# A change to a kernel

A Trainium2 kernel in raw Bass. Each change is traced through the code before it is run; then its result is given, and at the end why.

## The inputs

From the reference program:

~~~python
kernel_name = 'mk_perceiver_d1_seqx_r8_f64f98'
~~~

The reference program's inputs, by name, type and shape:

~~~text
x: float32 [1, 64, 256]
ctx_2048: float32 [1, 6272, 256]
itok_BxS_0_1023: int32 [1, 64]
L0_xattn_W_kvc: float32 [256, 64]
L0_xattn_W_dq: float32 [256, 96]
L0_xattn_W_uq: float32 [96, 2048]
L0_xattn_W_qr: float32 [96, 1024]
L0_xattn_W_uk: float32 [64, 2048]
L0_xattn_W_kr: float32 [64, 64]
L0_xattn_W_uv: float32 [64, 2048]
L0_xattn_W_o: float32 [2048, 256]
L0_attn_Wq: float32 [128, 256]
L0_attn_Wk: float32 [128, 256]
L0_attn_Wkg1: float32 [16, 256]
L0_attn_Wkg2: float32 [128, 16]
L0_attn_bkg2: float32 [128]
L0_attn_Wv: float32 [256, 256]
L0_attn_Wg: float32 [256, 256]
L0_attn_bg: float32 [256]
L0_attn_Wo: float32 [256, 256]
L0_ffn_router_w: float32 [256, 8]
L0_ffn_router_b: float32 [8]
L0_ffn_expert_w: float32 [8, 256, 256]
L0_ffn_expert_b: float32 [8, 256]
L0_ffn_proj_w: float32 [256, 256]
L0_ffn_proj_b: float32 [256]
L0_ffn_norm_w: float32 [256]
~~~

## The kernel

This version passes the check below. Parts that the changes do not touch are left out, as marked.

~~~python
from contextlib import ExitStack
import numpy as np
import concourse.bass as bass
from concourse import mybir
F32 = mybir.dt.float32
BF16 = mybir.dt.bfloat16
I32 = mybir.dt.int32
U32 = mybir.dt.uint32
ALU = mybir.AluOpType
ACT = mybir.ActivationFunctionType
AX = mybir.AxisListType
RADD = bass.bass_isa.ReduceOp.add
P = 128
T = 64
D = 256
DC = D // P
LK = 6272
H = 16
HP = H // 2
HD = 128
KVC, QC, R = 64, 96, 64
HALF = R // 2
LOOKBACK = 8
WIN = LOOKBACK + 1
# ... lines 25 to 29 left out
QPC = 8
NCH = T // QPC
KPC = QPC * WIN
NEG = -1e30
SHIFT = 1000.0
# ... lines 35 to 40 stand in the diff
GLA_EPS = 1e-5
E = 8
EH = E // 2
HPIECES = [[(0, D, 6)], [(0, D, 7)], [(0, D, 0)], [(0, P, 1), (P, D, 4)]]
RMS_EPS = 1e-6
SEG = dict(key=NG, row=T, koff=NG, moff=WIN)
C1 = dict(ident=P, dq=DC * QC)
C2 = dict(kvct=P, kr=R, block=KPC, cosq=NG * HALF, sinq=NG * HALF, headsum=H, twice=T, iota=E,
          kvc=DC * KVC)
# ... lines 50 to 56 stand in the diff
    at = 0
    for n, w in parts.items():
        if n == name:
# ... lines 60 to 66 stand in the diff
        def sb(name, cols, dt=F32, rows=P):
            return ctx.enter_context(nc.sbuf_tensor(name, [rows, *cols], dt))
        def sem(name):
            return ctx.enter_context(nc.semaphore(name))
# ... lines 71 to 76 stand in the diff
        uqk = sb("uqk", [H, QC + KVC])
        aq = sb("aq", [H, KVC])
        qr = sb("qr", [H * R])
        uv = sb("uv", [H, KVC])
        wo = sb("wo", [H, D])
        gla = sb("gla", [DC, width(GLA)])
        kg2 = sb("kg2", [P + 1])
        rows = sb("rows", [width(ROWS)])
        router = sb("router", [DC, E])
# ... lines 86 to 94 stand in the diff
        def c1_(name):
            a, b = place(C1, name)
            return c1[:, a:b]
        def c2_(name):
            a, b = place(C2, name)
            return c2[:, a:b]
        def gla_(kc, name):
            a, b = place(GLA, name)
            return gla[:, kc, a:b]
        def rows_(name, n=T):
            a, b = place(ROWS, name)
            return rows[0:n, a:b]
        ident = c1_("ident")
# ... lines 108 to 129 left out
        eps5, eps6, one = consts[:, 0:1], consts[:, 1:2], consts[:, 2:3]
# ... lines 131 to 134 left out
        xn1 = sb("xn1", [D])
        xn1t = sb("xn1t", [DC * T])
        qct = sb("qct", [T])
# ... lines 138 to 148 left out
        vals = sb("vals", [NCH, KVC])
        s = sb("s", [NCH, KPC])
        nmax = sb("nmax", [NCH])
        p = sb("p", [NCH, KPC])
        psums = sb("psums", [NCH])
        rsum = sb("rsum", [NCH])
        pt = sb("pt", [NCH, P])
# ... lines 156 to 162 stand in the diff
        lnv2 = sb("lnv2", [T + 1])
        rstd2 = sb("rstd2", [T + 1])
        kg1 = sb("kg1", [T])
        az = sb("az", [T])
        minz = sb("minz", [T])
        ez = sb("ez", [T])
        lz = sb("lz", [T])
        logsig = sb("logsig", [T])
# ... lines 171 to 190 stand in the diff
        xm3t = sb("xm3t", [DC, T])
        xsq3 = sb("xsq3", [DC, T])
        lnv3 = sb("lnv3", [1])
# ... lines 194 to 200 left out
        gap = sb("gap", [1])
        tgap = sb("tgap", [1])
# ... lines 203 to 209 left out
        comb = qstate[:].rearrange("p (e v) t -> p e (v t)", e=EH)
        combt = sb("combt", [DC * T])
        y = sb("y", [D])
        ysq = sb("ysq", [D])
        yss = sb("yss", [1])
        ylnv = sb("ylnv", [1])
        yr = sb("yr", [1])
# ... lines 217 to 223 stand in the diff
        landed_wo = [sem(f"landed_wo{i}") for i in range(WO_PARTS)]
# ... lines 225 to 239 stand in the diff
        mean_step = sem("mean_step")
        act_step = sem("act_step")
        dve_step = sem("dve_step")
        def stepper(eng, step_sem):
            count = [0]
            def after(ins):
                count[0] += 1
                ins.then_inc(step_sem, 1)
                eng.wait_ge(step_sem, count[0])
# ... lines 249 to 251 left out
        def _(sp):
            def load(dst, src, signal):
                sp.dma_start(dst, src).then_inc(signal, 16)
# ... lines 255 to 262 left out
            sp.wait_ge(landed["c2"], 16)
            load(qr[0:QC, :], qr_in, landed["qr"])
            sp.wait_ge(landed_uqk[1], 16)
            load(uv[:].rearrange("p h n -> p (h n)"), uv_in, landed["uv"])
            n = H * D // WO_PARTS
            for i in range(WO_PARTS):
                load(wo[:].rearrange("p h n -> p (h n)")[:, i * n:(i + 1) * n],
# ... lines 270 to 276 stand in the diff
                     expert_b_in[g:g + 1, :].broadcast_to([T, EH * D]), landed["expert_b"])
            for kc in range(DC):
                load(expert[:, kc].rearrange("p e n -> p (e n)"),
                     expert_in[:, kc * E * D:(kc + 1) * E * D], landed_expert[kc])
            load(proj[:].rearrange("p c n -> p (c n)"), proj_in, landed["proj"])
            sp.wait_ge(done["fin"], 1)
            sp.dma_start(out, fin[0:T, :]).then_inc(landed["out"], 16)
            sp.wait_ge(landed["out"], 16)
        @block.gpsimd
        def _(pool):
# ... lines 287 to 295 left out
            with pool.If(some_outside > 0):
# ... lines 297 to 299 left out
                with pool.Fori(0, MTURN) as turn:
                    pool.dma_start(wide[:], rows_by_turn[:, bass.ds(turn * MROW, MROW), 0:D]
                                   ).then_inc(landed["wide"], 16)
                    pool.wait_ge(landed["wide"], turn * 16 + 16)
                    pool.tensor_tensor(sums[:], sums[:], wide[:], ALU.add).then_inc(done["sums"], 1)
# ... lines 305 to 308 left out
                for g in range(NG):
                    pool.wait_ge(landed_key[g], 16)
                    mean_after(pool.tensor_scalar(share[:], total[:], outside[:, g:g + 1], 1.0 / LK,
                                             ALU.mult, ALU.mult))
                    mean_after(pool.tensor_scalar(keys[:, g, 0:D], keys[:, g, 0:D],
                                             inside[:, g:g + 1], None, ALU.mult))
# ... lines 315 to 324 stand in the diff
            act.dma_start(x[0:T, :], x_in).then_inc(landed["x"], 16)
            act.preload_act_table_set("natural_log_exp_and_others")
            act.wait_ge(done["consts"], 3)
            act.wait_ge(done["mv1"], 1)
            after(act.activation(lnv[0:T, :], mv[0:T, 1:2], ACT.Ln, bias=eps5[0:T, :]))
            act.activation(rstd[0:T, :], lnv[0:T, :], ACT.Exp, scale=-0.5).then_inc(
                done["rstd1"], 1)
            act.wait_ge(done["xn1t_ps"], 1)
            act.copy(xn1t[:], bank[0][:, 0:P]).then_inc(done["xn1t"], 1)
            act.wait_ge(done["qct_ps"], 1)
            act.copy(qct[0:QC, :], bank[0][0:QC, P:P + T]).then_inc(done["qct"], 1)
            act.wait_ge(done["aq_ps"], 1)
            act.copy(aq[0:QC, 0:HP, :], bank[1][0:QC, :].rearrange("p (h c) -> p h c", c=KVC)).then_inc(done["aq"], 1)
# ... lines 338 to 346 left out
            act.copy(kv[:, 0:4].rearrange("p g s c -> p (g s c)"), bank[1][:]).then_inc(done["kv"], 1)
            act.wait_ge(done["kv"], 1)
            act.copy(kr_[:, 0:4, 0:KVC], kv[:, 0:4, 0, :]).then_inc(done["kr_c"], 1)
            act.wait_ge(done["kv_ps"], 2)
            act.copy(kv[:, 4].rearrange("p s c -> p (s c)"), bank[2][:, 0:P]).then_inc(done["kv"], 1)
            act.wait_ge(done["kv"], 2)
            act.copy(kr_[:, 4, 0:KVC], kv[:, 4, 0, :]).then_inc(done["kr_c"], 1)
            act.wait_ge(done["qt_ps"], 1)
            act.copy(qt[:, :, 0:HP, :].rearrange("p c h q -> p h c q"),
                     bank[6][:].rearrange("p (h c q) -> p h c q", h=HP, q=QPC)).then_inc(done["qt"], 1)
            act.wait_ge(done["kt_ps"], 2)
            act.copy(kt[:, 512:640], bank[4][:, 0:P]).then_inc(done["kt"], 1)
            act.wait_ge(done["vals_ps"], 1)
            act.copy(vals[0:KPC], bank[5][0:KPC, :].rearrange("p (c v) -> p c v", v=KVC)).then_inc(
                done["vals"], 1)
            for c in range(NCH // 2):
                act.wait_ge(done["nmax"], 1)
                act.activation(p[:, c, :], s[:, c, :], ACT.Exp, bias=nmax[:, c:c + 1],
                               accum_out=psums[:, c:c + 1]).then_inc(done["exp"], 1)
            act.wait_ge(done["s_less_max"], 1)
            act.activation(p[:, NCH // 2:, :], s[:, NCH // 2:, :], ACT.Exp).then_inc(done["exp"], 1)
            for i in range(HP // 2):
# ... lines 369 to 383 stand in the diff
                done["az"], 1)
            act.wait_ge(done["az"], 1)
            after(act.activation(ez[:], az[:], ACT.Exp, scale=-1.0))
            act.activation(lz[:], ez[:], ACT.Ln, bias=one).then_inc(done["lz"], 1)
            act.wait_ge(done["logsig"], 1)
            for j in range(2):
                act.activation(gates[:, 8 * j:8 * j + 8, 1:T],
                               logsig[:, 1:T].unsqueeze(1).broadcast_to([P, 8, T - 1]), ACT.Exp,
# ... lines 392 to 420 stand in the diff
                    n += 1
                    act.wait_ge(done["h"], n)
                    act.activation(hs[:, e, a:b], h[:, e, a:b], ACT.Silu).then_inc(done["hs"], 1)
# ... lines 424 to 426 left out
            after(act.activation(ylnv[0:T, :], yss[0:T, :], ACT.Ln, bias=eps6[0:T, :],
                                 scale=1.0 / D))
            act.activation(yr[0:T, :], ylnv[0:T, :], ACT.Exp, scale=-0.5).then_inc(done["yr"], 1)
        @block.tensor
        def _(pe):
            def transpose_tokens(src, psum, signal):
                for kc in range(DC):
                    mm = pe.transpose(psum[:, kc * T:(kc + 1) * T],
                                      src[0:T, kc * P:(kc + 1) * P], ident[0:T, 0:T])
                mm.then_inc(signal, 1)
            def keep_clock(n, psum):
                for _ in range(n):
                    pe.matmul(psum[:], idle[:, 0:P], idle[:], start=True, stop=True)
            pe.wait_ge(done["idle"], 1)
            keep_clock(DUMMIES["xn1"], bank[7])
# ... lines 442 to 448 stand in the diff
                               xn1t[:, kc * T:(kc + 1) * T], start=kc == 0, stop=kc == DC - 1)
# ... lines 450 to 457 stand in the diff
                                   uqk[:, hh, 0:QC], uqk[:, hh, QC:], start=True, stop=True)
                mm.then_inc(done["aq_ps"], 1)
            def transpose_keys(g):
                pe.wait_ge(landed_key[g], 16)
                for kc in range(DC):
                    at = g % 2 * 256 + kc * P
# ... lines 464 to 476 left out
            pe.wait_ge(landed["c2"], 16)
            pe.wait_ge(done["qct"], 1)
            for kc in range(DC):
                half = slice(kc * KVC, (kc + 1) * KVC)
                pe.matmul(bank[5 * kc][:, 256:256 + R], c2_("kvct")[half, :], c2_("kr")[half, :],
                          start=True, stop=True).then_inc(done["wkk_ps"], 1)
# ... lines 483 to 488 left out
            pe.wait_ge(done["wkk"], 2)
            transpose_keys(4)
            pe.wait_ge(landed["qr"], 16)
# ... lines 492 to 510 left out
            for c in range(NCH):
# ... lines 512 to 514 left out
                if c % 4 == 3:
                    mm.then_inc(done["s_ps"], 1)
            for c in range(NCH):
                mm = pe.transpose(bank[5][0:KPC, c * KVC:(c + 1) * KVC],
# ... lines 519 to 555 stand in the diff
                                   start=kc == 0, stop=kc == DC - 1)
                mm.then_inc(signal, 1)
            def mean_by_token(psum, src):
                for half in range(2):
                    for kc in range(DC):
                        mm = pe.matmul(psum[half * T:(half + 1) * T, :], src[:, kc, :],
                                       over_d[:, 0:1], start=kc == 0, stop=kc == DC - 1)
# ... lines 563 to 578 stand in the diff
                                   start=kc == 0, stop=kc == DC - 1)
# ... lines 580 to 598 stand in the diff
            pe.wait_ge(done["kg1"], 1)
# ... lines 600 to 630 stand in the diff
                                   gla_(kc, "o")[:, n * P:(n + 1) * P],
                                   ogt[:, kc * T:(kc + 1) * T],
                                   start=kc == 0, stop=kc == DC - 1)
            mm.then_inc(done["y2_ps"], 1)
            keep_clock(DUMMIES["x2t"], bank[5])
            pe.wait_ge(done["x2t"], 1)
            mean_of(bank[2], x2t, done["mean3_ps"])
            keep_clock(DUMMIES["xm3t"], bank[5])
            pe.wait_ge(done["xm3t"], 1)
            pe.wait_ge(landed["router"], 16)
# ... lines 641 to 646 left out
            for i, src in enumerate((x2t, xm3t)):
                for kc in range(DC):
                    at = i * D + kc * P
# ... lines 650 to 667 left out
            for kc in range(DC):
                pe.wait_ge(done["comb"], EH + kc)
# ... lines 670 to 673 left out
            pe.wait_ge(done["combt"], 1)
            pe.wait_ge(landed["proj"], 16)
# ... lines 676 to 680 left out
        def _(dve):
            after = stepper(dve, dve_step)
            dve.memset(eps5, LN_EPS).then_inc(done["consts"], 1)
# ... lines 684 to 686 left out
            dve.memset(over_d[:], 1.0 / D).then_inc(done["over_d"], 1)
            def spread(per_chunk):
                return per_chunk.unsqueeze(2).broadcast_to([P, NCH // 2, KPC])
            dve.wait_ge(landed["seg"], 16)
# ... lines 691 to 694 left out
            dve.wait_ge(landed["x"], 16)
            after(dve.bn_stats(stats[0:T, :], x[0:T, :]))
            dve.bn_aggr(mv[0:T, :], stats[0:T, :]).then_inc(done["mv1"], 1)
# ... lines 698 to 702 left out
            dve.tensor_scalar(flag[:], lowest[:], -1.0, 1.0, ALU.mult, ALU.add).then_inc(
                done["flag"], 1)
            dve.wait_ge(done["mv1"], 1)
            dve.wait_ge(done["rstd1"], 1)
            dve.tensor_scalar(xn1[0:T, :], x[0:T, :], mv[0:T, 0:1], rstd[0:T, :],
                              ALU.subtract, ALU.mult).then_inc(done["xn1"], 1)
            after(dve.scalar_tensor_tensor(segv[:], segc[:, NG:], -SHIFT, inside[:, NG:], ALU.add,
                                           ALU.mult))
            after(dve.tensor_tensor(pos[:], segv[:].unsqueeze(2).broadcast_to([P, T, WIN]),
                                    seg_("moff").unsqueeze(1).broadcast_to([P, T, WIN]), ALU.add))
# ... lines 713 to 721 stand in the diff
                dve.tensor_copy(kw[:, kc, 1, :], bank[5 * kc][:, 256:256 + R]).then_inc(
                    done["wkk"], 1)
            dve.scalar_tensor_tensor(
                maskb[:], pos[:].rearrange("p (c q) m -> p c (q m)", c=NCH), NEG,
# ... lines 726 to 728 left out
            dve.tensor_copy(aq[0:QC, HP:, :],
                            bank[2][0:QC, :].rearrange("p (h c) -> p h c", c=KVC)).then_inc(
# ... lines 731 to 741 left out
            dve.tensor_tensor(cosr[:], rc[:, :, 0, :], rs[:, :, 1, :], ALU.add).then_inc(done["cosr"], 1)
# ... lines 743 to 745 left out
            for j, part in enumerate((slice(0, 4), slice(4, NG))):
# ... lines 747 to 756 left out
                dve.tensor_tensor(kr_[:, part, KVC + HALF:], rw[:, part, 0, :], ru[:, part, 1, :],
                                  ALU.add).then_inc(done["kr_r"], 1)
            dve.wait_ge(done["qt_ps"], 2)
            dve.tensor_copy(qt[:, :, HP:, :].rearrange("p c h q -> p h c q"),
                            bank[7][:].rearrange("p (h c q) -> p h c q", h=HP, q=QPC)).then_inc(
# ... lines 762 to 766 left out
            for j, half in enumerate((first, second)):
                dve.wait_ge(done["s_ps"], j + 1)
                dve.scalar_tensor_tensor(
                    s[:, half, :], bank[1 + j][:, 0:4 * KPC].rearrange("p (c k) -> p c k", k=KPC),
                    QK_SCALE, maskb[:, half, :], ALU.mult, ALU.add).then_inc(done["s"], 1)
                dve.wait_ge(done["s"], j + 1)
                dve.tensor_reduce(nmax[:, half], s[:, half, :], AX.X, ALU.max,
                                  negate=True).then_inc(done["nmax"], 1)
            dve.wait_ge(done["nmax"], 2)
            dve.tensor_tensor(s[:, second, :], s[:, second, :], spread(nmax[:, second]),
                              ALU.add).then_inc(done["s_less_max"], 1)
            dve.wait_ge(done["exp"], NCH // 2)
            after(dve.reciprocal(rsum[:, first], psums[:, first]))
            dve.tensor_tensor(p[:, first, :], p[:, first, :], spread(rsum[:, first]),
                              ALU.mult).then_inc(done["p"], 1)
            dve.wait_ge(done["exp"], NCH // 2 + 1)
            after(dve.tensor_reduce(psums[:, second], p[:, second, :], AX.X, ALU.add))
# ... lines 784 to 795 stand in the diff
                                    AX.X, ALU.add))
            for kc in range(DC):
                dve.scalar_tensor_tensor(wvc[:, kc], wvsum[:, kc].unsqueeze(2).broadcast_to([P, H, DV]),
                                         -1.0 / DV, gla_(kc, "v").rearrange("p (h v) -> p h v", v=DV),
                                         ALU.mult, ALU.add).then_inc(done["wvc"], 1)
            def residual(dst, psum, src, ready, signal):
                dve.wait_ge(ready, 1)
                dve.tensor_tensor(dst[:], psum[:, 0:P].rearrange("p (c t) -> p c t", c=DC), src[:],
                                  ALU.add).then_inc(signal, 1)
            def centre(dst, src, psum, ready, signal):
                dve.wait_ge(ready, 1)
# ... lines 807 to 823 stand in the diff
            dve.wait_ge(done["qk_ps"], 1)
            dve.scalar_tensor_tensor(ks[:], bank[4][:, T:2 * T], GK_SCALE, rstd2[:, 0:T],
                                     ALU.mult, ALU.mult).then_inc(done["ks"], 1)
# ... lines 827 to 834 stand in the diff
            dve.wait_ge(done["qs"], 1)
# ... lines 836 to 842 stand in the diff
                    done["kvt"], 1)
                dve.wait_ge(done["kvt"], j + 1)
                dve.wait_ge(done["gates"], j + 1)
                ins = dve.tensor_tensor_scan(state[:, v, :].rearrange("p v t -> p (v t)"),
                                             gates[:, v, :].rearrange("p v t -> p (v t)"),
                                             kvt[:, v, :].rearrange("p v t -> p (v t)"),
# ... lines 849 to 870 stand in the diff
            dve.wait_ge(done["lg_ps"], 1)
            dve.wait_ge(done["rstd3"], 1)
            after(dve.scalar_tensor_tensor(logits[:], bank[5][:, 0:E], rstd3[:],
                                           rows_("router_b", P), ALU.mult, ALU.add))
            after(dve.max(top[:], logits[:]))
            dve.tensor_tensor(gap[:], top[:, 0:1], top[:, 1:2], ALU.subtract).then_inc(done["gap"], 1)
            after(dve.max_index(topi[:], top[:], logits[:]))
            after(dve.tensor_copy(topf[:], topi[:]))
            dve.wait_ge(landed["expert_b"], 32)
            pieces = [(e, *piece) for e in range(EH) for piece in HPIECES[e]]
            def unsquashed(n):
                e, a, b, psum = pieces[n]
                dve.wait_ge(done["h_ps"], n + 1)
                dve.scalar_tensor_tensor(h[:, e, a:b], bank[psum][:, a:b], rstd3[:],
# ... lines 885 to 897 stand in the diff
                e, a, b, _ = pieces[n]
                dve.wait_ge(done["hs"], n + 1)
                if e == 0:
                    ins = dve.tensor_scalar(comb[:, 0, :], hs[:, 0, :], fw[:, 0:1], None, ALU.mult)
                else:
                    dve.wait_ge(done["comb"], e)
                    ins = dve.scalar_tensor_tensor(comb[:, e, a:b], hs[:, e, a:b], fw[:, e:e + 1],
                                                   comb[:, e - 1, a:b], ALU.mult, ALU.add)
                ins.then_inc(done["comb"], 1)
# ... lines 907 to 912 left out
            dve.tensor_copy(combt[:], bank[5][:, 0:P]).then_inc(done["combt"], 1)
            dve.wait_ge(done["xb"], 1)
            dve.wait_ge(done["y3_ps"], 1)
            dve.tensor_tensor(y[0:T, :], xb[0:T, :], bank[3][0:T, 0:D], ALU.add).then_inc(done["y"], 1)
            dve.wait_ge(done["y"], 1)
            after(dve.tensor_tensor(yn[0:T, :], y[0:T, :], rows_("norm_w"), ALU.mult))
            dve.wait_ge(done["yr"], 1)
            dve.scalar_tensor_tensor(fin[0:T, :], yn[0:T, :], yr[0:T, :], x2[0:T, :],
                                     ALU.mult, ALU.add).then_inc(done["fin"], 1)
def pack(parts, values, rows_=P):
# ... lines 923 to 935 left out
def kernel(**inputs):
# ... lines 937 to 943 left out
    seg = a["itok_BxS_0_1023"].reshape(T)
    seg_in = np.concatenate([seg[query], np.tile(seg, (P, 1)),
                             ((key % WIN) - LOOKBACK).reshape(NG, P).T,
                             np.tile(np.arange(WIN) + int(SHIFT), (P, 1))], axis=1).astype(seg.dtype)
    c1 = pack(C1, dict(ident=np.eye(P, dtype=np.float32), dq=by_chunk(w["xattn_W_dq"])))
    own = np.arange(P)[:, None] % QPC == np.arange(KPC)[None, :] // WIN
    c2 = pack(C2, dict(
# ... lines 951 to 954 left out
        headsum=(np.arange(P)[:, None] // DK == np.arange(H)[None, :]),
# ... lines 956 to 962 left out
    kg2 = np.zeros((P, P + 1), np.float32)
    kg2[:GLR, :P] = w["attn_Wkg2"].T
    kg2[:, P] = w["attn_bkg2"]
    arrays = dict(
        seg=seg_in,
        x=a["x"].reshape(T, D),
        c1=c1, c2=c2,
        ctx=np.concatenate([a["ctx_2048"].reshape(LK, D), cos, sin], axis=1),
        uqk=uqk,
        qr=w["xattn_W_qr"],
        uv=heads(w["xattn_W_uv"], KVC).transpose(2, 1, 0).reshape(P, -1),
# ... lines 974 to 980 stand in the diff
        proj=by_chunk(w["ffn_proj_w"]))
    arrays = {f"in_{k}": np.ascontiguousarray(v) for k, v in arrays.items()}
    nc = bacc.Bacc("TRN2", target_bir_lowering=False, num_devices=1)
# ... lines 984 to 989 left out
~~~

## The check

Each version is built for the chip and then run in the instruction-level simulator with its race detector on. The run must end, and the outputs must be finite and agree with the reference within bounds. A version can fail by a data race, a semaphore race, a deadlock, NaN or inf, wrong values, a read of memory that it has not written, or a refusal by the build. The simulator fills memory that was never written with NaN and refuses most reads of bytes that still belong to an earlier tile. The race detector takes semaphore waits and drains, with what follows from them, as order. Queue order serves between TensorE's matmuls and transposes, except in the row-tile case below; on another engine it does not order a compute instruction's write after an earlier compute instruction's read, whatever the distance. It also counts as data races, when nothing orders them, two engines on one PSUM bank and 32-partition quadrant, reads included; two matmuls from different row tiles of one tiling mode into one bank and quadrant; and two Pool instructions in which different Q7 cores both read or both write the same 16 partitions, the cores being counted from each operand's start partition. A wait on an engine's compute instruction covers its earlier compute instructions. Most reads of SBUF or PSUM bytes last written under another tensor's name are refused, padding included.

## Change 1, to the kernel above

~~~diff
--- before.py
+++ after.py
@@ -35,6 +35,7 @@
 QK_SCALE = float(1.0 / np.sqrt(np.float32(HD + R)))
 LN_EPS = 1e-5
 DK, DV = 8, 16
+HALF_V = DV // 2
 GLR = 16
 GK_SCALE = 128.0 ** -0.5
 GATE_NORM = 16.0
@@ -50,7 +51,7 @@
 UQK_PARTS = 2
 WO_PARTS = 4
 GLA = dict(q=P, k=P, kg1=GLR, v=D, g=D, o=D)
-ROWS = dict(bg=D, proj_b=D, norm_w=D, router_b=E)
+ROWS = dict(bg=P, proj_b=D, norm_w=D, router_b=E)
 def width(parts):
     return sum(parts.values())
 def place(parts, name):
@@ -60,7 +61,8 @@
             return at, at + w
         at += w
     raise KeyError(name)
-DUMMIES = dict(xn1=16, x1t=2, xm2t=2, kg1=1, qstate=4, og=9, ogt=1, x2t=2, xm3t=2, comb=4, combt=1)
+DUMMIES = dict(xn1=16, ctx=3, x1h=1, x1t=1, xm2t=1, kg1=2, qstate=9, og=8, ogt=1, x2t=2, xm3t=2,
+               comb=5, combt=1)
 def block_kernel(nc, seg_in, x_in, c1_in, c2_in, ctx_in, uqk_in, qr_in, uv_in, wo_in, gla_in,
                  kg2_in, rows_in, router_in, expert_in, expert_b_in, proj_in, out):
     with ExitStack() as ctx:
@@ -71,6 +73,7 @@
         bank = [ctx.enter_context(nc.psum_tensor(f"bank{i}", [P, 512], F32)) for i in range(8)]
         seg = sb("seg", [width(SEG)], I32)
         x = sb("x", [D])
+        xh = sb("xh", [P])
         c1 = sb("c1", [width(C1)])
         c2 = sb("c2", [width(C2) + DC * R])
         keys = sb("keys", [NG, ROW])
@@ -86,9 +89,7 @@
         expert = sb("expert", [DC, E, D])
         expert_b = sb("expert_b", [EH * D])
         proj = sb("proj", [DC, D])
-        def value_columns(j, a, b):
-            v = bank[2 + j][0:T, 0:P].rearrange("t (h v) -> t v h", v=8)[:, a:b, :]
-            return v.unsqueeze(3).broadcast_to([T, b - a, H, DK])
+        halves = [slice(j * T, (j + 1) * T) for j in range(2)]
         def seg_(name):
             a, b = place(SEG, name)
             return segf[:, a:b]
@@ -156,7 +157,7 @@
         ctxt = sb("ctxt", [HP, T])
         wvo = sb("wvo", [HP, D])
         over_d = sb("over_d", [P])
-        xt = sb("xt", [DC, T])
+        x1h = sb("x1h", [P])
         x1t = sb("x1t", [DC, T])
         xm2t = sb("xm2t", [DC, T])
         xsq2 = sb("xsq2", [DC, T])
@@ -171,20 +172,20 @@
         gates = sb("gates", [DV, T])
         qs = sb("qs", [T])
         ks = sb("ks", [T])
-        vrep = sb("vrep", [DV, H, DK])
+        vrep = sb("vrep", [HALF_V, H, DK])
         kvt = sb("kvt", [DV, T])
         state = sb("state", [DV, T])
         qstate = sb("qstate", [DV, T])
-        zg = sb("zg", [D])
-        sg = sb("sg", [D])
+        zg = sb("zg", [P])
+        sg = sb("sg", [P])
         wvsum = sb("wvsum", [DC, H])
         wvc = sb("wvc", [DC, H, DV])
-        osq = sb("osq", [H, DV])
-        ovar = sb("ovar", [H])
-        olnv = sb("olnv", [H])
-        orstd = sb("orstd", [H])
-        ocs = sb("ocs", [H, DV])
-        og = sb("og", [H, DV])
+        osq = sb("osq", [HP, DV])
+        ovar = sb("ovar", [HP])
+        olnv = sb("olnv", [HP])
+        orstd = sb("orstd", [HP])
+        ocs = sb("ocs", [HP, DV])
+        og = sb("og", [HP, DV])
         ogt = sb("ogt", [DC * T])
         x2t = sb("x2t", [DC, T])
         x2 = sb("x2", [D])
@@ -217,7 +218,7 @@
         yn = sb("yn", [D])
         fin = sb("fin", [D])
         landed = {n: sem(f"landed_{n}") for n in (
-            "seg", "x", "c1", "c2", "qr", "uv", "gla", "kg2", "rows", "router",
+            "seg", "x", "xh", "c1", "c2", "qr", "uv", "gla", "kg2", "rows", "router",
             "expert_b", "proj", "out", "wide")}
         landed_key = [sem(f"landed_key{g}") for g in range(NG)]
         landed_uqk = [sem(f"landed_uqk{i}") for i in range(UQK_PARTS)]
@@ -225,15 +226,15 @@
         landed_expert = [sem(f"landed_expert{i}") for i in range(2)]
         done = {n: sem(f"done_{n}") for n in (
             "consts", "idle", "sums", "kidx", "flag", "keys", "cosr", "maskb",
-            "mv1", "rstd1", "xn1", "xn1t_ps", "xn1t", "xt_ps", "xt", "wkk_ps", "wkk", "qct_ps", "qct",
+            "mv1", "rstd1", "xn1", "xn1t_ps", "xn1t", "wkk_ps", "wkk", "qct_ps", "qct",
             "aq_ps", "aq", "kin_ps", "kin_even", "kin_odd", "qt_ps", "qt", "kv_ps", "kv", "kr_c", "kr_r", "kt_ps", "kt",
-            "vals_ps", "vals", "s_ps", "s", "nmax", "s_less_max", "exp", "p", "pt_ps", "pt", "wvo_ps", "wvo",
-            "ctx_ps", "ctx", "y1_ps", "x1t", "over_d",
+            "vals_ps", "vals", "s_ps", "s", "nmax", "s_less_max", "exp", "p", "pt_ps", "pt_dve", "pt_act", "wvo_ps", "wvo",
+            "ctx_ps", "ctx", "y1_ps", "x1h", "x1t_ps", "x1t_act", "x1t_dve", "over_d",
             "mean2_ps", "xm2t", "xsq2", "var2_ps", "rstd2", "kg1_ps", "kg1", "v_ps", "v_act",
             "v_dve", "qk_ps", "qs", "ks", "kg_ps", "az", "minz", "lz", "logsig", "gates_start",
             "gates", "g_ps", "zg", "sg",
             "wvc", "vrep_ps", "kvt", "state", "qstate", "o_ps", "osq", "ovar", "orstd",
-            "og", "ogt_ps", "ogt", "y2_ps", "x2t",
+            "og", "ogt_ps", "ogt_act", "ogt_dve", "y2_ps", "x2t",
             "mean3_ps", "xm3t", "xsq3", "var3_ps", "rstd3", "x2_ps", "xn3", "xb", "lg_ps", "gap",
             "tgap", "h_ps", "h",
             "hs", "comb", "combt_ps", "combt", "y3_ps", "y", "yss", "yr", "fin")}
@@ -270,7 +271,10 @@
                      wo_in[:, i * n:(i + 1) * n], landed_wo[i])
             load(gla[:].rearrange("p c n -> p (c n)"), gla_in, landed["gla"])
             load(kg2[:], kg2_in, landed["kg2"])
-            load(rows[:], rows_in.broadcast_to([P, width(ROWS)]), landed["rows"])
+            for j in range(2):
+                load(rows[halves[j], :], rows_in[j:j + 1, :].broadcast_to([T, width(ROWS)]),
+                     landed["rows"])
+                load(xh[halves[j], :], x_in[:, j * P:(j + 1) * P], landed["xh"])
             load(router[:].rearrange("p c n -> p (c n)"), router_in, landed["router"])
             for g in range(2):
                 load(expert_b[g * T:(g + 1) * T, :],
@@ -315,10 +319,13 @@
                     mean_after(pool.tensor_tensor(keys[:, g, 0:D], keys[:, g, 0:D], share[:], ALU.add))
             pool.end_ifs()
             pool.memset(share[:, 0:1], 0.0).then_inc(done["keys"], 1)
-            pool.wait_ge(landed["rows"], 16)
+            pool.wait_ge(landed["rows"], 32)
             pool.wait_ge(done["xn3"], 1)
             pool.tensor_tensor(xb[0:T, :], xn3[0:T, :], rows_("proj_b"), ALU.add).then_inc(
                 done["xb"], 1)
+        def value_columns(b):
+            v = bank[b][:, 0:4 * H].rearrange("t (h v) -> t v h", v=4)
+            return v.unsqueeze(3).broadcast_to([P, 4, H, DK])
         @block.scalar
         def _(act):
             after = stepper(act, act_step)
@@ -369,15 +376,19 @@
                 act.wait_ge(done["wvo_ps"], i + 1)
                 act.copy(wvo[:, 2 * i:2 * i + 2, :].rearrange("p h n -> p (h n)"),
                          bank[(6, 7, 0, 4)[i]][:]).then_inc(done["wvo"], 1)
+            act.wait_ge(done["pt_ps"], 2)
+            act.copy(pt[0:KPC, 4:, :].rearrange("k c n -> k (c n)"), bank[1][0:KPC, :]).then_inc(
+                done["pt_act"], 1)
+            act.wait_ge(done["x1t_ps"], 1)
+            act.copy(x1t[:, 0, :], bank[3][:, 0:T]).then_inc(done["x1t_act"], 1)
             act.wait_ge(done["xm2t"], 1)
             act.activation(xsq2[:], xm2t[:], ACT.Square).then_inc(done["xsq2"], 1)
             act.wait_ge(done["var2_ps"], 1)
             after(act.activation(lnv2[:], bank[0][:, 0:T + 1], ACT.Ln, bias=eps5))
             act.activation(rstd2[:], lnv2[:], ACT.Exp, scale=-0.5).then_inc(done["rstd2"], 1)
             act.wait_ge(done["rstd2"], 1)
-            for a in (0, 4):
-                act.mul(vrep[0:T, a:a + 4], value_columns(0, a, a + 4),
-                        rstd2[0:T, T:T + 1]).then_inc(done["v_act"], 1)
+            act.wait_ge(done["v_ps"], 1)
+            act.mul(vrep[:, 0:4], value_columns(2), rstd2[:, T:T + 1]).then_inc(done["v_act"], 1)
             act.wait_ge(landed["kg2"], 16)
             act.wait_ge(done["kg_ps"], 1)
             act.activation(az[:], bank[5][:, 0:T], ACT.Abs, bias=kg2[:, P:P + 1]).then_inc(
@@ -392,29 +403,28 @@
                                scale=1.0 / GATE_NORM).then_inc(done["gates"], 1)
             act.preload_act_table(ACT.Silu)
             act.wait_ge(done["zg"], 1)
-            act.activation(sg[0:T, :], zg[0:T, :], ACT.Silu).then_inc(done["sg"], 1)
+            act.activation(sg[:], zg[:], ACT.Silu).then_inc(done["sg"], 1)
             act.preload_act_table_set("natural_log_exp_and_others")
             act.wait_ge(done["o_ps"], 1)
-            act.activation(osq[0:T], bank[1][0:T, 0:D].rearrange("p (v h) -> p h v", h=H),
+            act.activation(osq[:], bank[1][:, 0:P].rearrange("p (v h) -> p h v", h=HP),
                            ACT.Square).then_inc(done["osq"], 1)
             act.wait_ge(done["ovar"], 1)
-            after(act.activation(olnv[0:T, :], ovar[0:T, :], ACT.Ln, bias=eps5[0:T, :],
-                                 scale=1.0 / DV))
-            act.activation(orstd[0:T, :], olnv[0:T, :], ACT.Exp, scale=-0.5).then_inc(done["orstd"], 1)
+            after(act.activation(olnv[:], ovar[:], ACT.Ln, bias=eps5, scale=1.0 / DV))
+            act.activation(orstd[:], olnv[:], ACT.Exp, scale=-0.5).then_inc(done["orstd"], 1)
             act.wait_ge(done["ogt_ps"], 1)
-            act.copy(ogt[:], bank[2][:, 0:P]).then_inc(done["ogt"], 1)
+            act.copy(ogt[:, 0:T], bank[2][:, 0:T]).then_inc(done["ogt_act"], 1)
             act.wait_ge(done["xm3t"], 1)
             act.activation(xsq3[:], xm3t[:], ACT.Square).then_inc(done["xsq3"], 1)
             act.wait_ge(done["var3_ps"], 1)
             after(act.activation(lnv3[:], bank[4][:, 0:1], ACT.Ln, bias=eps5))
             act.activation(rstd3[:], lnv3[:], ACT.Exp, scale=-0.5).then_inc(done["rstd3"], 1)
             act.preload_act_table(ACT.Silu)
+            act.wait_ge(done["gap"], 1)
+            act.activation(tgap[:], gap[:], ACT.Tanh, scale=0.5).then_inc(done["tgap"], 1)
             act.wait_ge(done["x2_ps"], 1)
+            act.copy(x2[0:T, :], bank[2][0:T, 0:D])
             act.wait_ge(done["rstd3"], 1)
             act.mul(xn3[0:T, :], bank[2][0:T, D:], rstd3[0:T, :]).then_inc(done["xn3"], 1)
-            act.copy(x2[0:T, :], bank[2][0:T, 0:D])
-            act.wait_ge(done["gap"], 1)
-            act.activation(tgap[:], gap[:], ACT.Tanh, scale=0.5).then_inc(done["tgap"], 1)
             n = 0
             for e in range(EH):
                 for a, b, _ in HPIECES[e]:
@@ -442,7 +452,6 @@
             pe.wait_ge(landed["c1"], 16)
             pe.wait_ge(done["xn1"], 1)
             transpose_tokens(xn1, bank[0], done["xn1t_ps"])
-            transpose_tokens(x, bank[2], done["xt_ps"])
             pe.wait_ge(done["xn1t"], 1)
             for kc in range(DC):
                 mm = pe.matmul(bank[0][0:QC, P:P + T], dq[:, kc, :],
@@ -450,8 +459,6 @@
             mm.then_inc(done["qct_ps"], 1)
             def fold_uk(j):
                 pe.wait_ge(landed_uqk[j], 16)
-                if j == 1:
-                    pe.wait_ge(done["xt"], 1)
                 for i in range(HP):
                     hh = j * HP + i
                     mm = pe.matmul(bank[1 + j][0:QC, i * KVC:(i + 1) * KVC],
@@ -519,37 +526,51 @@
                                   kt[0:KVC, c * KPC:(c + 1) * KPC], ident[0:KVC, 0:KVC])
             mm.then_inc(done["vals_ps"], 1)
             pe.wait_ge(landed["uv"], 16)
-            for i in range(HP // 2):
+            def fold_uv(i):
                 pe.wait_ge(landed_wo[i], 16)
                 for hh in range(4 * i, 4 * i + 4):
                     half, at = hh % 2 * KVC, hh // 2 % 2 * D
                     mm = pe.matmul(bank[(6, 7, 0, 4)[i]][half:half + KVC, at:at + D],
                                    uv[:, hh, :], wo[:, hh, :], start=True, stop=True)
                 mm.then_inc(done["wvo_ps"], 1)
-            for c in range(NCH):
-                if c % 4 == 0:
-                    pe.wait_ge(done["p"], c // 4 + 1)
-                mm = pe.transpose(bank[(3, 1)[c // 4]][0:KPC, c % 4 * P:(c % 4 + 1) * P], p[:, c, :],
-                                  ident)
-                if c % 4 == 3:
-                    mm.then_inc(done["pt_ps"], 1)
+            def transpose_probs(j):
+                pe.wait_ge(done["p"], j + 1)
+                for c in range(4 * j, 4 * j + 4):
+                    mm = pe.transpose(bank[(3, 1)[j]][0:KPC, c % 4 * P:(c % 4 + 1) * P], p[:, c, :],
+                                      ident)
+                mm.then_inc(done["pt_ps"], 1)
+            for i in range(3):
+                fold_uv(i)
+            transpose_probs(0)
+            fold_uv(3)
+            transpose_probs(1)
             pe.wait_ge(done["vals"], 1)
             for c in range(NCH):
                 if c % 4 == 0:
-                    pe.wait_ge(done["pt"], c // 4 + 1)
+                    pe.wait_ge(done[("pt_dve", "pt_act")[c // 4]], 1)
                 probs = pt[0:KPC, c, :].rearrange("k (h e q) -> k h e q", e=2, q=QPC)
+                at = c % 4 * QPC
                 for half in range(2):
-                    dst = bank[5][half * KVC:(half + 1) * KVC, :].rearrange("v (h t) -> v h t", t=T)
-                    mm = pe.matmul(dst[:, :, c * QPC:(c + 1) * QPC], vals[0:KPC, c, :],
-                                   probs[:, :, half, :], start=True, stop=True)
-            mm.then_inc(done["ctx_ps"], 1)
-            pe.wait_ge(done["ctx"], 1)
+                    dst = bank[(5, 2)[c // 4]][half * KVC:(half + 1) * KVC, 0:HP * T // 2]
+                    mm = pe.matmul(dst.rearrange("v (h t) -> v h t", h=HP)[:, :, at:at + QPC],
+                                   vals[0:KPC, c, :], probs[:, :, half, :], start=True, stop=True)
+                if c % 4 == 3:
+                    mm.then_inc(done["ctx_ps"], 1)
             pe.wait_ge(done["wvo"], 4)
-            for n in range(DC):
+            keep_clock(DUMMIES["ctx"], bank[7])
+            pe.wait_ge(done["ctx"], 2)
+            for j in range(2):
                 for hp in range(HP):
-                    mm = pe.matmul(bank[2][:, n * T:(n + 1) * T], wvo[:, hp, n * P:(n + 1) * P],
-                                   ctxt[:, hp, :], start=hp == 0, stop=hp == HP - 1)
+                    mm = pe.matmul(bank[6][halves[j], 0:P], ctxt[:, hp, :],
+                                   wvo[:, hp, j * P:(j + 1) * P], start=hp == 0, stop=hp == HP - 1)
             mm.then_inc(done["y1_ps"], 1)
+            def transpose_halves(banks, src, signal):
+                for j in range(2):
+                    pe.transpose(bank[banks[j]][:, 0:T], src[halves[j], :],
+                                 ident[halves[j], halves[j]]).then_inc(signal, 1)
+            keep_clock(DUMMIES["x1h"], bank[7])
+            pe.wait_ge(done["x1h"], 1)
+            transpose_halves((3, 1), x1h, done["x1t_ps"])
             def mean_of(psum, src, signal):
                 for kc in range(DC):
                     mm = pe.matmul(psum[:, 0:T], over_d[:], src[:, kc, :],
@@ -563,16 +584,12 @@
                 return mm
             keep_clock(DUMMIES["x1t"], bank[7])
             pe.wait_ge(done["over_d"], 1)
-            pe.wait_ge(done["x1t"], 1)
-            mean_of(bank[3], x1t, done["mean2_ps"])
+            pe.wait_ge(done["x1t_act"], 1)
+            pe.wait_ge(done["x1t_dve"], 1)
+            mean_of(bank[4], x1t, done["mean2_ps"])
             keep_clock(DUMMIES["xm2t"], bank[7])
             pe.wait_ge(done["xm2t"], 1)
             pe.wait_ge(landed["gla"], 16)
-            def x_by_token(psum, name):
-                for kc in range(DC):
-                    mm = pe.matmul(psum, xm2t[:, kc, :], gla_(kc, name),
-                                   start=kc == 0, stop=kc == DC - 1)
-                return mm
             def x_by_feature(psum, name):
                 for kc in range(DC):
                     mm = pe.matmul(psum, gla_(kc, name), xm2t[:, kc, :],
@@ -580,19 +597,18 @@
                 return mm
             x_by_feature(bank[1][0:GLR, 0:T], "kg1").then_inc(done["kg1_ps"], 1)
             pe.wait_ge(done["wvc"], 2)
-            def values(j):
-                for kc in range(DC):
-                    mm = pe.matmul(bank[2 + j][0:T, 0:P], xm2t[:, kc, :],
-                                   wvc[:, kc, :, 8 * j:8 * j + 8],
-                                   start=kc == 0, stop=kc == DC - 1)
-                mm.then_inc(done["v_ps"], 1)
-            values(0)
             pe.wait_ge(done["xsq2"], 1)
             for kc in range(DC):
                 pe.matmul(bank[0][:, 0:T], over_d[:], xsq2[:, kc, :],
                           start=kc == 0, stop=kc == DC - 1)
             mean_by_token(bank[0][:, T:T + 1], xsq2).then_inc(done["var2_ps"], 1)
-            values(1)
+            for i in range(2):
+                for j in range(2):
+                    for kc in range(DC):
+                        v = HALF_V * j + 4 * i
+                        mm = pe.matmul(bank[2 + i][halves[j], 0:4 * H], xm2t[:, kc, :],
+                                       wvc[:, kc, :, v:v + 4], start=kc == 0, stop=kc == DC - 1)
+                mm.then_inc(done["v_ps"], 1)
             x_by_feature(bank[4][:, 0:T], "q")
             x_by_feature(bank[4][:, T:2 * T], "k").then_inc(done["qk_ps"], 1)
             keep_clock(DUMMIES["kg1"], bank[7])
@@ -600,31 +616,35 @@
             pe.wait_ge(landed["kg2"], 16)
             pe.matmul(bank[5][:, 0:T], kg2[0:GLR, 0:P], kg1[0:GLR, :], start=True,
                       stop=True).then_inc(done["kg_ps"], 1)
-            x_by_token(bank[0][0:T, 0:D], "g").then_inc(done["g_ps"], 1)
-            for v in range(DV):
+            for j in range(2):
+                for kc in range(DC):
+                    mm = pe.matmul(bank[0][halves[j], 0:P], xm2t[:, kc, :],
+                                   gla_(kc, "g")[:, j * P:(j + 1) * P],
+                                   start=kc == 0, stop=kc == DC - 1)
+            mm.then_inc(done["g_ps"], 1)
+            for v in range(HALF_V):
                 if v % 4 == 0:
-                    pe.wait_ge(done["v_act" if v < 8 else "v_dve"], v // 4 % 2 + 1)
-                mm = pe.transpose(bank[6 + v // 8][:, v % 8 * T:(v % 8 + 1) * T],
-                                  vrep[0:T, v].rearrange("p h k -> p (h k)"), ident[0:T, 0:T])
-                if v % 8 == 7:
-                    mm.then_inc(done["vrep_ps"], 1)
+                    pe.wait_ge(done[("v_act", "v_dve")[v // 4]], 1)
+                for j in range(2):
+                    mm = pe.transpose(bank[6 + j][:, v * T:(v + 1) * T],
+                                      vrep[halves[j], v].rearrange("p h k -> p (h k)"),
+                                      ident[halves[j], halves[j]])
+            mm.then_inc(done["vrep_ps"], 1)
             pe.wait_ge(done["minz"], 1)
             keep_clock(DUMMIES["qstate"], bank[5])
             for v in range(DV):
                 if v % 8 == 0:
                     pe.wait_ge(done["qstate"], v // 8 + 1)
-                mm = pe.matmul(bank[1][0:T, v * H:(v + 1) * H], qstate[:, v, :], c2_("headsum"),
-                               start=True, stop=True)
+                for j in range(2):
+                    mm = pe.matmul(bank[1][halves[j], v * HP:(v + 1) * HP], qstate[:, v, :],
+                                   c2_("headsum")[:, j * HP:(j + 1) * HP], start=True, stop=True)
             mm.then_inc(done["o_ps"], 1)
             keep_clock(DUMMIES["og"], bank[5])
             pe.wait_ge(done["og"], 1)
-            for kc in range(DC):
-                mm = pe.transpose(bank[2][:, kc * T:(kc + 1) * T],
-                                  og[0:T].rearrange("p h v -> p (h v)")[:, kc * P:(kc + 1) * P],
-                                  ident[0:T, 0:T])
-            mm.then_inc(done["ogt_ps"], 1)
+            transpose_halves((2, 0), og[:].rearrange("p h v -> p (h v)"), done["ogt_ps"])
             keep_clock(DUMMIES["ogt"], bank[5])
-            pe.wait_ge(done["ogt"], 1)
+            pe.wait_ge(done["ogt_act"], 1)
+            pe.wait_ge(done["ogt_dve"], 1)
             for n in range(DC):
                 for kc in range(DC):
                     mm = pe.matmul(bank[3][:, n * T:(n + 1) * T],
@@ -713,9 +733,6 @@
             after(dve.tensor_scalar(posc[:], pos[:], float(LOOKBACK), float(LK - 1 + LOOKBACK),
                                     ALU.max, ALU.min))
             after(dve.tensor_tensor(pos[:], pos[:], posc[:], ALU.not_equal))
-            dve.wait_ge(done["xt_ps"], 1)
-            dve.tensor_copy(xt[:].rearrange("p c t -> p (c t)"), bank[2][:, 0:P]).then_inc(
-                done["xt"], 1)
             dve.memset(gates[:, :, 0:1], 0.0).then_inc(done["gates_start"], 1)
             for kc in range(DC):
                 dve.wait_ge(done["wkk_ps"], kc + 1)
@@ -784,12 +801,15 @@
             after(dve.reciprocal(rsum[:, second], psums[:, second]))
             dve.tensor_tensor(p[:, second, :], p[:, second, :], spread(rsum[:, second]),
                               ALU.mult).then_inc(done["p"], 1)
+            dve.wait_ge(done["pt_ps"], 1)
+            dve.tensor_copy(pt[0:KPC, 0:4, :].rearrange("k c n -> k (c n)"),
+                            bank[3][0:KPC, :]).then_inc(done["pt_dve"], 1)
             for j in range(2):
-                dve.wait_ge(done["pt_ps"], j + 1)
-                dve.tensor_copy(pt[0:KPC, 4 * j:4 * j + 4, :].rearrange("k c n -> k (c n)"),
-                                bank[(3, 1)[j]][0:KPC, :]).then_inc(done["pt"], 1)
-            dve.wait_ge(done["ctx_ps"], 1)
-            dve.tensor_copy(ctxt[:].rearrange("p h t -> p (h t)"), bank[5][:]).then_inc(done["ctx"], 1)
+                dve.wait_ge(done["ctx_ps"], j + 1)
+                dve.tensor_copy(
+                    ctxt[:, :, j * T // 2:(j + 1) * T // 2],
+                    bank[(5, 2)[j]][:, 0:HP * T // 2].rearrange("p (h t) -> p h t", h=HP)).then_inc(
+                    done["ctx"], 1)
             dve.wait_ge(landed["gla"], 16)
             a, b = place(GLA, "v")
             after(dve.tensor_reduce(wvsum[:], gla[:, :, a:b].rearrange("p c (h v) -> p c h v", v=DV),
@@ -807,17 +827,20 @@
                 dve.tensor_tensor(dst[:], src[:],
                                   psum[:, 0:T].unsqueeze(1).broadcast_to([P, DC, T]),
                                   ALU.subtract).then_inc(signal, 1)
-            dve.wait_ge(done["xt"], 1)
-            residual(x1t, bank[2], xt, done["y1_ps"], done["x1t"])
-            dve.wait_ge(done["x1t"], 1)
-            centre(xm2t, x1t, bank[3], done["mean2_ps"], done["xm2t"])
+            dve.wait_ge(landed["xh"], 32)
+            dve.wait_ge(done["y1_ps"], 1)
+            dve.tensor_tensor(x1h[:], xh[:], bank[6][:, 0:P], ALU.add).then_inc(done["x1h"], 1)
+            dve.wait_ge(done["x1t_ps"], 2)
+            dve.tensor_copy(x1t[:, 1, :], bank[1][:, 0:T]).then_inc(done["x1t_dve"], 1)
+            dve.wait_ge(done["x1t_act"], 1)
+            dve.wait_ge(done["x1t_dve"], 1)
+            centre(xm2t, x1t, bank[4], done["mean2_ps"], done["xm2t"])
             dve.wait_ge(done["kg1_ps"], 1)
             dve.wait_ge(done["rstd2"], 1)
             dve.tensor_tensor(kg1[0:GLR, :], bank[1][0:GLR, 0:T], rstd2[0:GLR, 0:T],
                               ALU.mult).then_inc(done["kg1"], 1)
             dve.wait_ge(done["v_ps"], 2)
-            dve.tensor_scalar(vrep[0:T, 8:12], value_columns(1, 0, 4), rstd2[0:T, T:T + 1], None,
-                              ALU.mult).then_inc(done["v_dve"], 1)
+            dve.tensor_scalar(vrep[:, 4:8], value_columns(3), rstd2[:, T:T + 1], None, ALU.mult).then_inc(done["v_dve"], 1)
             dve.wait_ge(done["az"], 1)
             dve.tensor_scalar(minz[:], bank[5][:, 0:T], kg2[:, P:P + 1], 0.0, ALU.add,
                               ALU.min).then_inc(done["minz"], 1)
@@ -827,8 +850,6 @@
             dve.wait_ge(done["minz"], 1)
             dve.wait_ge(done["lz"], 1)
             dve.tensor_tensor(logsig[:], minz[:], lz[:], ALU.subtract).then_inc(done["logsig"], 1)
-            dve.tensor_scalar(vrep[0:T, 12:16], value_columns(1, 4, 8), rstd2[0:T, T:T + 1], None,
-                              ALU.mult).then_inc(done["v_dve"], 1)
             dve.tensor_tensor(qs[:], bank[4][:, 0:T], rstd2[:, 0:T], ALU.mult).then_inc(
                 done["qs"], 1)
             dve.wait_ge(done["ks"], 1)
@@ -836,7 +857,7 @@
             dve.wait_ge(done["gates_start"], 1)
             for j in range(2):
                 v = slice(8 * j, 8 * j + 8)
-                dve.wait_ge(done["vrep_ps"], j + 1)
+                dve.wait_ge(done["vrep_ps"], 1)
                 dve.tensor_tensor(kvt[:, v, :],
                                   bank[6 + j][:].rearrange("p (v t) -> p v t", t=T),
                                   ks[:].unsqueeze(1).broadcast_to([P, 8, T]), ALU.mult).then_inc(
@@ -849,22 +870,24 @@
                                              0.0, ALU.mult, ALU.add)
                 ins.then_inc(done["state"], 1)
                 if j == 0:
-                    dve.wait_ge(landed["rows"], 16)
+                    dve.wait_ge(landed["rows"], 32)
                     dve.wait_ge(done["g_ps"], 1)
-                    dve.scalar_tensor_tensor(zg[0:T, :], bank[0][0:T, 0:D], rstd2[0:T, T:T + 1],
-                                             rows_("bg"), ALU.mult, ALU.add).then_inc(done["zg"], 1)
+                    dve.scalar_tensor_tensor(zg[:], bank[0][:, 0:P], rstd2[:, T:T + 1],
+                                             rows_("bg", P), ALU.mult, ALU.add).then_inc(done["zg"], 1)
                 dve.wait_ge(done["state"], j + 1)
                 dve.tensor_tensor(qstate[:, v, :], state[:, v, :],
                                   qs[:].unsqueeze(1).broadcast_to([P, 8, T]), ALU.mult).then_inc(
                     done["qstate"], 1)
             dve.wait_ge(done["osq"], 1)
-            dve.tensor_reduce(ovar[0:T, :], osq[0:T], AX.X, ALU.add).then_inc(done["ovar"], 1)
+            dve.tensor_reduce(ovar[:], osq[:], AX.X, ALU.add).then_inc(done["ovar"], 1)
             dve.wait_ge(done["sg"], 1)
-            after(dve.tensor_tensor(ocs[0:T], bank[1][0:T, 0:D].rearrange("p (v h) -> p h v", h=H),
-                                    sg[0:T, :].rearrange("p (h v) -> p h v", h=H), ALU.mult))
+            after(dve.tensor_tensor(ocs[:], bank[1][:, 0:P].rearrange("p (v h) -> p h v", h=HP),
+                                    sg[:].rearrange("p (h v) -> p h v", h=HP), ALU.mult))
             dve.wait_ge(done["orstd"], 1)
-            dve.tensor_tensor(og[0:T], ocs[0:T], orstd[0:T, :].unsqueeze(2).broadcast_to([T, H, DV]),
+            dve.tensor_tensor(og[:], ocs[:], orstd[:].unsqueeze(2).broadcast_to([P, HP, DV]),
                               ALU.mult).then_inc(done["og"], 1)
+            dve.wait_ge(done["ogt_ps"], 2)
+            dve.tensor_copy(ogt[:, T:], bank[0][:, 0:T]).then_inc(done["ogt_dve"], 1)
             residual(x2t, bank[3], x1t, done["y2_ps"], done["x2t"])
             dve.wait_ge(done["x2t"], 1)
             centre(xm3t, x2t, bank[2], done["mean3_ps"], done["xm3t"])
@@ -885,13 +908,13 @@
                                          expert_b[:, e * D + a:e * D + b], ALU.mult,
                                          ALU.add).then_inc(done["h"], 1)
             unsquashed(0)
+            unsquashed(1)
             dve.wait_ge(done["tgap"], 1)
             dve.tensor_scalar(w1[:], tgap[:], 0.5, 0.5, ALU.mult, ALU.add)
             after(dve.tensor_scalar(w2[:], tgap[:], -0.5, 0.5, ALU.mult, ALU.add))
             dve.wait_ge(landed["c2"], 16)
             dve.tensor_scalar(fw1[:], c2_("iota"), topf[:, 0:1], w1[:], ALU.is_equal, ALU.mult)
             after(dve.tensor_scalar(fw2[:], c2_("iota"), topf[:, 1:2], w2[:], ALU.is_equal, ALU.mult))
-            unsquashed(1)
             dve.tensor_tensor(fw[0:T, :], fw1[0:T, 0:EH], fw2[0:T, 0:EH], ALU.add)
             after(dve.tensor_tensor(fw[T:, :], fw1[T:, EH:], fw2[T:, EH:], ALU.add))
             def combine(n):
@@ -974,7 +997,8 @@
         wo=w["xattn_W_o"].reshape(H, HD, D).transpose(1, 0, 2).reshape(P, -1),
         gla=g.transpose(1, 0, 2).reshape(P, -1),
         kg2=kg2,
-        rows=np.concatenate([w["attn_bg"], w["ffn_proj_b"], w["ffn_norm_w"], w["ffn_router_b"]])[None],
+        rows=np.stack([np.concatenate([half, w["ffn_proj_b"], w["ffn_norm_w"], w["ffn_router_b"]])
+                       for half in w["attn_bg"].reshape(2, P)]),
         router=by_chunk(w["ffn_router_w"]),
         expert=w["ffn_expert_w"].reshape(E, DC, P, D).transpose(2, 1, 0, 3).reshape(P, -1),
         expert_b=w["ffn_expert_b"].reshape(2, EH * D),
~~~

### Trace

1. Hunks in order.
 - Constants: `HALF_V = 8`, `ROWS` bg shrinks to 128 (width 648), new `DUMMIES`.
 - Buffers: `xh`, `x1h` new; `xt` gone; `vrep`, `zg`, `sg`, `osq`..`og` shrink; `halves` are rows 0:64 and 64:128.
 - Semaphores: `xh`, `pt_dve`, `pt_act`, `x1h`, `x1t_ps`, `x1t_act`, `x1t_dve`, `ogt_act`, `ogt_dve` in; `xt_ps`, `xt`, `pt`, `x1t`, `ogt` out.
 - SP: two loads each for `rows` and `xh`. Pool: waits rows 32.
 - ACT: copies of bank 1 to `pt`, bank 3 to `x1t`, bank 2 to `ogt`; one `vrep` mul; tgap before the x2 copies.
 - PE: x transposes gone; `fold_uv(3)` between the probability transposes; ctx in banks 5 and 2; y1 in bank 6 by token halves; x1h transposes to banks 3, 1; mean2 in bank 4; v, g, o by halves; og to banks 2, 0.
 - DVE: matching reads; `unsquashed(1)` earlier. Host: `rows` stacked as two rows.

2. Loads. Are two DMAs on one semaphore waited at a partial count? `rows` gets 16+16 and both shown consumers wait 32; `xh` likewise. No printed partial wait remains. `rows_in[j:j+1]` needs 648 elements: 128+256+256+8 = 648. Rows 0:64 carry bg half 0, rows 64:128 half 1; the other fields repeat on both. `rows_("router_b", P)` is read by DVE after its own 32 wait.

3. Removed x transpose. It wrote bank 2, read by DVE, and `fold_uk(1)` waited `xt` before rewriting bank 2. Writer, reader and wait go together, and `xt` has no remaining printed reader.

4. Probability phase: can it lock up? PE does fold_uv 0,1,2 and then waits `p >= 1`. DVE gives that after exp 4, which ACT issues before the wvo copies. fold_uv(3) waits only its load. transpose_probs(1) waits `p >= 2`, which needs exp 5, also ahead of wvo on ACT. ACT then waits wvo_ps 1..4 and pt_ps 2, all produced. No cycle. Bank 1 held scores read by DVE for `s`, finished before p. Bank 3 goes to DVE at pt_ps 1 while PE moves on to banks 4 and 1, so no bank is shared.

5. Context. c=0: bank 5, at=0; c=3: at=24, increment 1; c=4: waits `pt_act`, bank 2, at=0; c=7: at=24, increment 2. The view is 256 columns as (8, 32). DVE copies bank 5 into `ctxt[:, :, 0:32]` and bank 2 into `32:64`; token c*8+q lands at its own index. Bank 5 was last read for `vals`, which PE waits on; bank 2 by DVE for s, before p 2. While DVE reads bank 5, PE writes bank 2.

6. y1. `keep_clock(DUMMIES["ctx"], bank[7])` follows `wvo >= 4`, so ACT has left banks 6, 7, 0, 4. For j=0, stationary ctxt [128,64] and moving wvo columns 0:128 give [64,128] on partitions 0:64; j=1 takes 64:128. The groups occupy different quadrants, and the Trainium skill's PSUM page makes `first_mm` clearing per bank and written quadrants, so j=1's start leaves j=0 intact. `xh` is laid out the same way, so `x1h` is x plus y1.

7. `transpose_halves`. Source and `ident[halves[j], halves[j]]` both start at 64 for j=1, and that block is an identity. Row tiles 0 and 64 write separate banks (3,1), later (2,0). Is `x1t_ps >= 1` a semaphore race, if j=1 finishes first? The skill's TensorE page states that matmuls in different tiles start and end in program order, so the first increment is j=0's and ACT's read of bank 3 is covered. DVE waits 2 for bank 1. Old readers of banks 3 and 1 were pt_dve and pt_act, waited in the c loop at c=0 and c=4.

8. x1t readers. PE waits both signals before mean2; DVE waits both before `centre`, including its own write. Bank 4 was free after wvo 4, and q/k rewrite it only after xm2t, when centre has read it.

9. Values. i=0,j=0 takes v 0:4; j=1 takes 8:12; i=1 gives 4:8 and 12:16. Output is 64 columns in (h, 4). `value_columns` returns [128,4,16,8], equal to `vrep[:, 0:4]`. Bank 2+i: bank 2 was released by ctx 2, bank 3 by x1t_act. ACT reads bank 2 at v_ps 1 while PE fills bank 3; DVE waits 2. `rstd2[:, T:T+1]` is valid on both halves because `mean_by_token` writes `psum[half * T:(half + 1) * T]`.

10. vrep transposes. v=0 waits v_act 1, v=4 waits v_dve 1. Half j goes to bank 6+j, column v*64, giving value 8j+v; `kvt[:, 8j:8j+8]` reads exactly that. The last trip, v=7, ends at column 512. Bank 6 was read for x1h, which is waited. Bank 7 was written by full-array dummies just before, with no semaphore between them and the row-64 transpose. Is this across row tiles? Dummies use all 128 rows, another tiling mode, and the check names only two row tiles of one mode; queue order serves. Within bank 7 all eight transposes use row tile 64.

11. g and o. g writes bank 0 after PE waits kg1, which follows rstd2 and so ACT's Ln read. zg is [128,128]. o at v=15, j=1 writes `[64:128, 120:128]` with head columns 8:16; the read view (v h) with h=8 matches. Bank 1's kg1 read is waited. ACT's osq and DVE's ocs both read bank 1, but DVE waits osq first. The product with sg uses h*16+v inside the half, matching `g` columns and the bg halves.

12. ogt. Bank 2 was released by v_act; bank 0 by zg, in DVE order before qstate 2 and og. ACT copies columns 0:64 and DVE the rest; PE waits both before y2, and mean3 then rewrites bank 2 after ACT's read. Bank 3 for y2 was released by v_dve.

13. ACT reorder. Could gap depend on something after it? gap needs lg_ps and rstd3; rstd3 is earlier on ACT. The ACT outputs that tgap now goes ahead of are x2 and xn3; xn3 goes only to Pool, x2 to DVE's fin after yr. Lines 650 to 667 of PE are left out, but nothing printed there could need xn3. `unsquashed(1)` waits h_ps 2 from PE, not tgap. fw1 and fw2 still finish before fw through `after`.

14. Legality and space. No Pool operand is in PSUM, DVE takes at most one PSUM tensor per instruction, and two-SBUF-input operands start at partition 0. SBUF use falls, since vrep alone drops 1024 fp32 per partition.

15. Weighing: no fault emerged. Riskiest is the bank 7 transpose from rows 64:128 after the dummies, closed by the differing tiling modes, along with the x1t_ps count across two row tiles, closed by in-order matmul completion. A residual doubt is the left-out PE lines. The forecast is a pass.

Verdict before the run: it passes the check (chance of passing: 84 in 100).

### Result

The version passed the check.

## Why change 1 passed

A near version failed with a data race:

~~~text
PsumBankConflict: PSUM bank conflict (core 0): Activation READ(bank2) and the earlier PE WRITE(bank2) both use PSUM bank 2, partitions 0-31, and nothing orders them: the earlier instruction is PE instruction #187 and engine Activation is only synchronized with PE instructions through #185.
Prior Instruction I-549 :  PE Matmult out=[dt.float32@bank2_set:[[512, 64], [1, 64]]] in=[dt.float32@wvc_set+256:[[512, 128], [16, 16], [1, 4]], dt.float32@xm2t_set+64:[[128, 128], [1, 64]]] start_tensor_calc=False stop_tensor_calc=True tile_size=(128, 64) tile_position=(0, 0) 
[cut]
~~~

From that version to this one:

~~~diff
--- before.py
+++ after.py
@@ -388,4 +388,5 @@
             act.activation(rstd2[:], lnv2[:], ACT.Exp, scale=-0.5).then_inc(done["rstd2"], 1)
             act.wait_ge(done["rstd2"], 1)
+            act.wait_ge(done["v_ps"], 1)
             act.mul(vrep[:, 0:4], value_columns(2), rstd2[:, T:T + 1]).then_inc(done["v_act"], 1)
             act.wait_ge(landed["kg2"], 16)
~~~

The easiest place to break was ACT's read of bank 2 in `act.mul(vrep[:, 0:4], value_columns(2), ...)`. In the passing kernel before the change, `values(0)` filled bank 2 before the matmuls that raise `var2_ps`. ACT's `act.wait_ge(done["var2_ps"], 1)` therefore covered it, by the check's rule that a wait on an engine's compute instruction covers its earlier compute instructions. Change 1 issues all value matmuls after `var2_ps`, so that wait, and `rstd2` which rests on it, no longer cover bank 2.

The line that keeps it right is `act.wait_ge(done["v_ps"], 1)`. The increment stands after both j at i=0, so it covers all four bank 2 matmuls.

The near version lacks only that line. Its message names an Activation read of bank 2 against PE #187, with Activation synchronized through #185. Input offsets `wvc_set+256` and `xm2t_set+64`, with tile position (0, 0), identify the write as i=0, j=0, kc=1. That #185 is the `var2_ps` matmul is likely, not printed. DVE's side is held by `dve.wait_ge(done["v_ps"], 2)`.

The bank conflict rule comes from the check and the message. The Trainium skill's PSUM page also calls two engines on one bank and quadrant a hardware error.

The trace in hindsight. The forecast was right. Step 9 decided it: "ACT reads bank 2 at v_ps 1". It did not say that the order through `var2_ps` was lost, and step 15 ranked bank 7 and `x1t_ps` as riskier.

False statements:
- Step 1, "y1 in bank 6 by token halves": each half holds all 64 tokens and 128 feature columns.
- Step 10, "just before": one kg2 matmul and four g matmuls stand between the dummies and the transposes.
- Step 14, "two-SBUF-input operands start at partition 0": `fw1[T:, EH:]` and `fw2[T:, EH:]` both start at 64, in one quadrant.

The pass settles, for the check, the bank 7 and `x1t_ps` doubts. Step 13 left the PE lines open; the pass excludes a deadlock there. Step 4 did not show that the earlier readers of banks 6, 7, 0 and 4 were done before the `fold_uv` matmuls; that rests partly on left-out lines.

To carry over. When a change moves matmuls past the increment that a reader on another engine waits for, recheck which semaphore now covers each PSUM bank that reader touches.
